# A change to a kernel

A Trainium2 kernel in raw Bass. Each change is traced through the code before it is run; then its result is given, and at the end why.

## The inputs

From the reference program:

~~~python
kernel_name = 'mk_adj_preln_d2_adj_r2_c246d4'
~~~

The reference program's inputs, by name, type and shape:

~~~text
x: float32 [32, 256, 512]
adj: float32 [256, 256]
L0_gnn_W_lang: float32 [512, 512]
L0_gnn_W_grav: float32 [512, 512]
L0_gnn_W_V: float32 [512, 512]
L0_gnn_W_O: float32 [512, 512]
L0_gnn_gate_logit: float32 []
L0_gnn_log_sigma: float32 []
L1_gnn_bias: float32 [512]
~~~

## The kernel

This version passes the check below. Parts that the changes do not touch are left out, as marked.

~~~python
from contextlib import ExitStack
import concourse.bass as bass
from concourse import mybir
F32 = mybir.dt.float32
F32R = mybir.dt.float32r
ALU = mybir.AluOpType
ACT = mybir.ActivationFunctionType
P = 128
LN_EPS = 1e-5
EPS = 1e-8
def adjacency_block(nc, x, adj, w_lang_t, w_grav_t, w_v, w_o_t, gate_logit, log_sigma, bias, out):
    B, N, D = x.shape
    DC = D // P
    NC = N // P
    GP = 2
    C = GP * NC
    PAIRS = B // GP
    assert (D, N) == (512, 256) and PAIRS % 2 == 0 and PAIRS >= 4 and DC == C == 4
    x_pairs = x.rearrange("(p g) (k r) d -> p r (g k) d", g=GP, r=P)
    out_pairs = out.rearrange("(p g) (k r) d -> p r (g k) d", g=GP, r=P)
    with ExitStack() as ctx:
        def sb(name, shape, dt=F32):
            return ctx.enter_context(nc.sbuf_tensor(name, shape, dt))
        def hi_lo(name, shape):
            return [sb(name + "_hi", shape, F32R), sb(name + "_lo", shape, F32R)]
        def sem(name):
            return ctx.enter_context(nc.semaphore(name))
        ring = [ctx.enter_context(nc.psum_tensor(f"ring{j}", [P, 512], F32)) for j in range(3)]
        rows = ctx.enter_context(nc.psum_tensor("rows", [P, GP, N], F32))
        gram_l = [ctx.enter_context(nc.psum_tensor(f"gram_l{b}", [P, NC, N], F32)) for b in range(GP)]
        gram_g = [ctx.enter_context(nc.psum_tensor(f"gram_g{b}", [P, NC, N], F32)) for b in range(GP)]
        k_turned = gram_l
        PLACES = [(name, j) for name in ("zl_lo", "zg_lo", "x1_ready", "v_lo") for j in range(4)]
        TURNS_AND_OUTPUTS = [("hT_lo", 0), ("hT_lo", 1), ("out_ready", 0), ("hT_lo", 2), ("out_ready", 1), ("hT_lo", 3),
                             ("out_ready", 2), ("out_ready", 3)]
        H_TURNED = {0: gram_l[0], 1: gram_l[1], 3: gram_l[0]}
# ... lines 37 to 50 left out
        w_lang = hi_lo("w_lang", [P, DC, D])
        w_grav = hi_lo("w_grav", [P, DC, D])
        w_vo = hi_lo("w_vo", [P, DC, D])
        x_in = [sb(f"x_in{i}", [P, C, D]) for i in range(2)]
        x1 = sb("x1", [P, C, D])
        h = sb("h", [P, C, D])
        hT = hi_lo("hT", [P, DC, C * P])
        zl_parts = sb("zl_parts", [P, 2, DC, C * P], F32R)
        zg_parts = sb("zg_parts", [P, 2, DC, C * P], F32R)
        zl = [zl_parts[:, 1], zl_parts[:, 0]]
        zg = [zg_parts[:, 1], zg_parts[:, 0]]
# ... lines 62 to 65 left out
        blocks_l = sb("blocks_l", [P, GP, 2, P])
        blocks_g = sb("blocks_g", [P, GP, 2, P])
        kT = [hi_lo(f"kT{b}", [P, NC, N]) for b in range(GP)]
        h1s = hi_lo("h1s", [P, C, D])
# ... lines 70 to 74 left out
        st0, st1 = sb("st0", [P, C, 6]), sb("st1", [P, C, 6])
        mv0, mv1 = sb("mv0", [P, C, 2]), sb("mv1", [P, C, 2])
        ve0, rs0, nm0 = col("ve0"), col("rs0"), col("nm0")
        ve1, rs1, nm1 = col("ve1"), col("rs1"), col("nm1")
        nrm2, nrm2c, rn, sq = col("nrm2"), col("nrm2c"), col("rn"), col("sq")
        rn_s = [col("rn_hi", dt=F32R), col("rn_lo", dt=F32R)]
        sq_s = [col("sq_hi", dt=F32R), col("sq_lo", dt=F32R)]
# ... lines 82 to 97 left out
        S = {n: sem(n) for n in names}
        def after(eng, name, per, p, n):
            value = per * p + n
            if isinstance(value, int) and value <= 0:
                return
            eng.wait_ge(S[name], value)
        def standing_alone(eng):
            eng.sem_inc(S["wait_carrier"], 1)
        f = lambda t: t.bitcast(F32)
        def pairs(eng, one_pair):
            one_pair(0, 0, first=True)
            with eng.Fori(0, (PAIRS - 2) // 2) as turn:
                one_pair(2 * turn + 1, 1)
                one_pair(2 * turn + 2, 0)
            one_pair(PAIRS - 1, 1, last=True)
        def ring_bank(name, j):
            if name == "hT_lo" and j in H_TURNED:
                return H_TURNED[j][:].rearrange("p k n -> p (k n)")
            return ring[place_of(name, j) % 3][:]
        flat = lambda bank: bank[:].rearrange("p k n -> p (k n)")
        LAST = {
            ("x1_ready", 0): (flat(gram_g[0]), ("y_lin", GP, PAIRS - 1, 1)),
            ("x1_ready", 1): (flat(gram_g[1]), ("y_lin", GP, PAIRS - 1, 2)),
            ("x1_ready", 2): (ring_bank("out_ready", 1), ("out_ready", C, PAIRS - 1, 2)),
            ("x1_ready", 3): (ring_bank("out_ready", 2), ("out_ready", C, PAIRS - 1, 3)),
            ("out_ready", 0): (ring_bank("out_ready", 3), ("out_ready", C, PAIRS - 1, 4)),
            ("out_ready", 1): (flat(rows), ("sqb", 1, PAIRS - 1, 1)),
            ("out_ready", 2): (flat(gram_l[0]), ("kT_lo", GP, PAIRS - 1, 1)),
            ("out_ready", 3): (flat(gram_l[1]), ("kT_lo", GP, PAIRS - 1, 2)),
        }
        def result_bank(name, j, p):
            return LAST[name, j][0] if isinstance(p, int) and p == PAIRS - 1 else ring_bank(name, j)
        block = ctx.enter_context(nc.Block())
        @block.sync
        def _(sp):
            def load(p, par, c):
                sp.dma_start(x_in[par][:, c, :], x_pairs[p][:, c, :]).then_inc(S[f"ld_x_{c}"], 16)
            for c in range(C):
                load(0, 0, c)
# ... lines 137 to 144 left out
            sp.dma_start(raw_o[:], by_rows(w_o_t)).then_inc(S["ld_wo"], 16)
            sp.wait_ge(S["c_wv_lo"], 1)
            for c in range(C):
                load(1, 1, c)
            def store(q, c):
                after(sp, "out_ready", C, q + 1, c + 1)
                sp.dma_start(out_pairs[q][:, c, :], x1[:, c, :]).then_inc(S[f"st_out_{c}"], 16)
            def one_pair(p, par, first=False, last=False):
                if not first:
                    for c in range(C):
                        if not last:
                            after(sp, "x_moved", C, p - 1, c + 1)
                            load(p + 1, 1 - par, c)
                    for c in range(C):
                        store(p - 1, c)
            pairs(sp, one_pair)
            for c in range(C):
                store(PAIRS - 1, c)
            for c in range(C):
                sp.wait_ge(S[f"st_out_{c}"], 16 + 16 * PAIRS)
        @block.tensor
        def _(pe):
            def product(dst, lhs, rhs, terms, then=None):
                todo = [(lhs(a, t), rhs(b, t)) for t in range(terms) for a, b in ((0, 0), (0, 1), (1, 0))]
                for n, (l, r) in enumerate(todo):
                    mm = pe.matmul(dst, l, r, start=(n == 0), stop=(n == len(todo) - 1))
                if then is not None:
                    mm.then_inc(S[then], 1)
# ... lines 173 to 193 left out
            def project_z(p, reader, w, done, split=None):
                for j in range(DC):
                    dst = bank(reader, j, p)
                    if split is not None:
                        pe.wait_ge(S[split], j + 1)
                    product(dst, lambda a, t: w[a][:, t, j * P:(j + 1) * P], lambda b, t: hT[b][:, t, :], DC, done)
            def project_v(p, js, first):
                for j in js:
                    dst = bank("v_lo", j, p, ("c_vo_lo", 0, 0, DC) if first and j < 3 else None)
                    product(dst, lambda a, t: hT[a][:, t, j * P:(j + 1) * P], lambda b, t: w_vo[b][:, t, :], DC, "mm_v")
# ... lines 204 to 208 left out
                    mm = pe.matmul(dst[b][:, 1, :], z[0][:, t, (c + 1) * P:(c + 2) * P],
                                   parts[:, :, t, (c + 1) * P:(c + 2) * P], start=(t == 0), stop=(t == DC - 1))
                mm.then_inc(S[done], 1)
            def mirror(p, dst, blocks, copied, done):
                for b in range(GP):
                    after(pe, copied, GP, p, b + 1)
                    pe.matmul(dst[b][:, 1, P:2 * P], blocks[:, b, 1, :], ident[:], is_transpose=True,
                              start=False, stop=True, skip_group_check=True)
                    pe.transpose(dst[b][:, 1, 0:P], blocks[:, b, 0, :], ident[:]).then_inc(S[done], 1)
            def spread(done):
                for a in range(2):
                    mm = pe.matmul(rows[:].rearrange("p a n -> p (a n)"), ones_r[:], diag[a][:].rearrange("p c r -> p (c r)"),
                                   start=(a == 0), stop=(a == 1))
                mm.then_inc(S[done], 1)
            def turn_k(q, bs=range(GP)):
                for b in bs:
                    after(pe, "k_ready", GP, q, b + 1)
                    for m in range(NC):
                        for k in range(NC):
                            mm = pe.transpose(k_turned[b][:, m, k * P:(k + 1) * P], kl[b][:, k, m * P:(m + 1) * P], ident[:])
                    mm.then_inc(S["mm_kt"], 1)
            def last_bank(name, j):
                dst, read = LAST[name, j]
                after(pe, *read)
                return dst
            def attend(p, js=range(C)):
                for j in js:
                    b, k = divmod(j, NC)
                    dst = last_bank("x1_ready", j) if isinstance(p, int) and p == PAIRS else bank("x1_ready", j, p)
                    after(pe, "kT_lo", GP, p - 1, b + 1)
                    product(dst, lambda a, t: kT[b][a][:, t, k * P:(k + 1) * P], lambda a, t: v[a][:, NC * b + t, :], NC, "mm_o")
            def convolve_chunk(p, j, prior=None):
                b, m = divmod(j, NC)
                dst = last_bank("out_ready", j) if isinstance(p, int) and p == PAIRS else bank("out_ready", j, p, prior)
                after(pe, "h1_lo", C, p - 1, NC * (b + 1))
                product(dst, lambda a, t: adj2[a][:, t, m * P:(m + 1) * P], lambda a, t: h1s[a][:, NC * b + t, :], NC, "mm_l")
            def one_pair(p, par, first=False, last=False):
                after(pe, "hT_lo", DC, p, DC)
                if first:
                    project_z(p, "zl_lo", w_lang, "mm_zl", "c_lang_lo")
# ... lines 249 to 257 left out
                    turn_k(p - 1)
                    project_z(p, "zg_lo", w_grav, "mm_zg")
                    attend(p)
                after(pe, "zl_lo", DC, p, DC)
                for b in range(GP):
                    gram(gram_l, zl, zl_parts, b, "mm_gl")
                after(pe, "zg_lo", DC, p, DC)
                for b in range(GP):
                    after(pe, "y_lin", GP, p - 1, b + 1)
                    gram(gram_g, zg, zg_parts, b, "mm_gg")
                mirror(p, gram_l, blocks_l, "blocks_l_out", "mm_fix_l")
                project_v(p, (0,), first)
                mirror(p, gram_g, blocks_g, "blocks_g_out", "mm_fix_g")
# ... lines 271 to 276 left out
                spread("mm_bcg")
                project_v(p, (3,), first)
                for name, j in TURNS_AND_OUTPUTS:
                    if name == "hT_lo" and not last:
                        turn_h_chunk(p, j)
                    if name == "out_ready" and not first:
                        convolve_chunk(p, j, ("v_lo", C, p, C - 1) if last and j == 3 else None)
            pe.wait_ge(S["c_ident"], 2)
            for j in range(C):
                turn_h_chunk(-1, j)
            pe.wait_ge(S["c_ones"], 3)
            pairs(pe, one_pair)
            for b in range(GP):
                turn_k(PAIRS - 1, (b,))
                attend(PAIRS, (NC * b, NC * b + 1))
            for j in range(C):
                convolve_chunk(PAIRS, j)
        @block.scalar
        def _(act):
            def round_hi(dst, src, done):
                act.activation(dst, src, ACT.Copy).then_inc(S[done], 1)
            def split_hi(p, made, place, dst, done, js=range(4)):
                for j in js:
                    after(act, made, 4, p, j + 1)
                    round_hi(dst[0][:, j, :], ring_bank(place, j), done)
            def normalise_h(p, par):
# ... lines 303 to 306 left out
                for c in range(C):
                    act.activation(h[:, c, :], x_in[par][:, c, :], ACT.Relu, bias=nm0[:, c:c + 1],
                                   scale=rs0[:, c:c + 1]).then_inc(S["h_ready"], 1)
            def normalise_h1(q, cs=range(C), half=0):
                after(act, "norm1", 1, q, half + 1)
                for c in cs:
                    act.activation(h1s[0][:, c, :], x1[:, c, :], ACT.Relu, bias=nm1[:, c:c + 1],
                                   scale=rs1[:, c:c + 1]).then_inc(S["h1_hi"], 1)
            def copy_blocks(p, g, blocks, made, done):
                for b in range(GP):
                    after(act, made, GP, p, b + 1)
                    act.activation(blocks[:, b].rearrange("p a n -> p (a n)"),
                                   g[b][:].rearrange("p k n -> p (k n)")[:, P:3 * P], ACT.Copy).then_inc(S[done], 1)
            def copy_sq_rows(p):
                after(act, "mm_bcg", 1, p, 1)
                act.activation(sq_b[:], rows[:], ACT.Copy).then_inc(S["sqb"], 1)
            def gauss(q, b):
                after(act, "y_dist", C, q, NC * (b + 1))
                act.activation(kg[b][:], kg[b][:], ACT.Exp, scale=scal[:, NEG_INV:NEG_INV + 1]).then_inc(S["kg_exp"], 1)
            def scale_g(q, b):
                after(act, "col_g", 3 * GP, q, 3 * (b + 1))
                for k in range(NC):
                    c = NC * b + k
                    act.activation(kg[b][:, k, :], kg[b][:, k, :], ACT.Copy, scale=fac_g[:, c:c + 1]).then_inc(S["kg_scaled"], 1)
            def kernel_hi(q, bs=range(GP)):
                for b in bs:
                    after(act, "mm_kt", GP, q, b + 1)
                    round_hi(kT[b][0][:], k_turned[b][:], "kT_hi")
            normalise_h(0, 0)
            split_hi(0, "mm_t", "hT_lo", hT, "hT_hi")
            act.wait_ge(S["ld_small"], 48)
            act.activation(scal[:, E_GATE:E_GATE + 1], scal[:, GATE:GATE + 1], ACT.Exp, scale=-1.0).then_inc(S["c_exp"], 1)
            act.activation(scal[:, SIGMA:SIGMA + 1], scal[:, LSIG:LSIG + 1], ACT.Exp).then_inc(S["c_exp"], 1)
            act.wait_ge(S["ld_grav"], 16)
            round_hi(w_grav[0][:], raw_grav[:], "c_grav_hi")
            def one_pair(p, par, first=False, last=False):
                q = p - 1
                if first:
                    split_hi(p, "mm_zl", "zl_lo", zl, "zl_hi", (0, 1))
                    act.wait_ge(S["ld_wv"], 16)
                    round_hi(wv_s[0][:], raw_v[:], "c_wv_hi")
                    split_hi(p, "mm_zl", "zl_lo", zl, "zl_hi", (2, 3))
                    act.wait_ge(S["ld_wo"], 16)
                    round_hi(wo_s[0][:], raw_o[:], "c_wo_hi")
                    split_hi(p, "mm_zg", "zg_lo", zg, "zg_hi")
                    split_hi(0, "mm_wvo", "x1_ready", w_vo, "c_vo_hi")
                    copy_blocks(p, gram_l, blocks_l, "mm_gl", "blocks_l_out")
                    copy_blocks(p, gram_g, blocks_g, "mm_gg", "blocks_g_out")
                else:
                    gauss(q, 0)
                    gauss(q, 1)
                    split_hi(p, "mm_zl", "zl_lo", zl, "zl_hi", (0,))
                    scale_g(q, 0)
                    split_hi(p, "mm_zl", "zl_lo", zl, "zl_hi", (1,))
                    scale_g(q, 1)
                    split_hi(p, "mm_zl", "zl_lo", zl, "zl_hi", (2, 3))
                    kernel_hi(q)
                    split_hi(p, "mm_zg", "zg_lo", zg, "zg_hi")
                    copy_blocks(p, gram_l, blocks_l, "mm_gl", "blocks_l_out")
                    normalise_h1(q)
                    copy_blocks(p, gram_g, blocks_g, "mm_gg", "blocks_g_out")
                split_hi(p, "mm_v", "v_lo", v, "v_hi", (0, 1))
                if not last:
                    normalise_h(p + 1, 1 - par)
                split_hi(p, "mm_v", "v_lo", v, "v_hi", (2,))
                copy_sq_rows(p)
                split_hi(p, "mm_v", "v_lo", v, "v_hi", (3,))
                if not last:
                    split_hi(p + 1, "mm_t", "hT_lo", hT, "hT_hi")
            pairs(act, one_pair)
            last_pair = PAIRS - 1
            gauss(last_pair, 0)
            gauss(last_pair, 1)
            scale_g(last_pair, 0)
            kernel_hi(last_pair, (0,))
            scale_g(last_pair, 1)
            kernel_hi(last_pair, (1,))
            for b in range(GP):
                normalise_h1(last_pair, (NC * b, NC * b + 1), half=b)
        @block.vector
        def _(dve):
            def rest_lo(dst, src, hi, done):
                dve.tensor_tensor(dst, src, f(hi), ALU.subtract).then_inc(S[done], 1)
            def split_lo(p, made, place, dst, done, js=range(4)):
                for j in js:
                    after(dve, made, 4, p, j + 1)
                    rest_lo(dst[1][:, j, :], ring_bank(place, j), dst[0][:, j, :], done)
# ... lines 394 to 396 left out
            def load_statistics(p, par, cs):
                for c in cs:
                    after(dve, f"ld_x_{c}", 16, p, 16)
                    statistics(x_in[par], st0, "stat0", (c,))
            def mean_variance(p, st, mv, made, var, cs=range(C)):
                after(dve, made, C, p, cs[-1] + 1)
                standing_alone(dve)
                for c in cs:
                    dve.bn_aggr(mv[:, c, :], st[:, c, :]).then_inc(S[var], 1)
            def shift(p, mv, rs, nm, rstd, norm, cs=range(C), half=0):
                after(dve, rstd, 2, p, 2 * half + 2)
                at = slice(cs[0], cs[-1] + 1)
                dve.scalar_tensor_tensor(out=nm[:, at], in0=mv[:, at, 0], scalar=-1.0, in1=rs[:, at],
                                         op0=ALU.mult, op1=ALU.mult).then_inc(S[norm], 1)
            def complete(p, g, blocks, made, done):
                for b in range(GP):
                    after(dve, made, GP, p, b + 1)
                    block_11 = g[b][:, 1, P:2 * P]
                    dve.tensor_tensor(block_11, block_11, blocks[:, b, 1, :], ALU.add).then_inc(S[done], 1)
# ... lines 416 to 475 left out
            def kernel_lo(q, bs=range(GP)):
                for b in bs:
                    after(dve, "kT_hi", GP, q, b + 1)
                    rest_lo(kT[b][1][:], k_turned[b][:], kT[b][0][:], "kT_lo")
            def residual(q, cs=range(C)):
                for c in cs:
                    after(dve, "mm_o", C, q, c + 1)
                    after(dve, "x_moved", C, q, c + 1)
                    dve.tensor_tensor(x1[:, c, :], x1[:, c, :], result_bank("x1_ready", c, q), ALU.add).then_inc(S["x1_ready"], 1)
                    after(dve, "x1_ready", C, q, c + 1)
                    statistics(x1, st1, "stat1", (c,))
            def affine_h1(q, cs=range(C), half=0):
                after(dve, "norm1", 1, q, half + 1)
                for c in cs:
                    dve.tensor_scalar(h[:, c, :], x1[:, c, :], rs1[:, c:c + 1], nm1[:, c:c + 1],
                                      ALU.mult, ALU.add).then_inc(S["h1_f"], 1)
            def split_h1(q, cs=range(C)):
                for c in cs:
                    after(dve, "h1_f", C, q, c + 1)
                    after(dve, "h1_hi", C, q, c + 1)
                    dve.scalar_tensor_tensor(out=h1s[1][:, c, :], in0=h[:, c, :], scalar=0.0, in1=f(h1s[0][:, c, :]),
                                             op0=ALU.max, op1=ALU.subtract).then_inc(S["h1_lo"], 1)
            def finish(q, cs=range(C)):
                for c in cs:
                    after(dve, "x1_bias", C, q, c + 1)
                    after(dve, "mm_l", C, q, c + 1)
                    dve.tensor_tensor(x1[:, c, :], x1[:, c, :], result_bank("out_ready", c, q), ALU.add).then_inc(S["out_ready"], 1)
            dve.sem_inc(S["out_ready"], C)
            for c in range(C):
# ... lines 505 to 540 left out
            for n, step in enumerate(steps):
                step().then_inc(S["c_col"], 1)
                dve.wait_ge(S["c_col"], n + 1)
            def one_pair(p, par, first=False, last=False):
                q = p - 1
                if first:
                    split_lo(p, "zl_hi", "zl_lo", zl, "zl_lo", (0, 1))
# ... lines 548 to 556 left out
                    shift(1, mv0, rs0, nm0, "rstd0", "norm0")
                    dve.wait_ge(S["c_mask"], 2)
                else:
                    distance(q, 0)
                    distance(q, 1)
                    split_lo(p, "zl_hi", "zl_lo", zl, "zl_lo", (0,))
                    sum_gauss(q, 0)
                    sum_gauss(q, 1)
                    split_lo(p, "zl_hi", "zl_lo", zl, "zl_lo", (1,))
                    mix(q, 0)
                    mix(q, 1)
                    split_lo(p, "zl_hi", "zl_lo", zl, "zl_lo", (2, 3))
                    kernel_lo(q)
                    split_lo(p, "zg_hi", "zg_lo", zg, "zg_lo", (0, 1))
                    if not last:
                        load_statistics(p + 1, 1 - par, (0, 1))
                    split_lo(p, "zg_hi", "zg_lo", zg, "zg_lo", (2,))
                    if not last:
                        load_statistics(p + 1, 1 - par, (2, 3))
                        mean_variance(p + 1, st0, mv0, "stat0", "var0")
                    split_lo(p, "zg_hi", "zg_lo", zg, "zg_lo", (3,))
                    if not last:
                        shift(p + 1, mv0, rs0, nm0, "rstd0", "norm0")
                    residual(q)
                    mean_variance(q, st1, mv1, "stat1", "var1")
                    shift(q, mv1, rs1, nm1, "rstd1", "norm1")
# ... lines 583 to 596 left out
                split_lo(p, "v_hi", "v_lo", v, "v_lo", (1,))
                factor_l(p)
                split_lo(p, "v_hi", "v_lo", v, "v_lo", (2,))
                if last:
                    distance(p, 0)
                    distance(p, 1)
                split_lo(p, "v_hi", "v_lo", v, "v_lo", (3,))
                if last:
                    sum_gauss(p, 0)
                    mix(p, 0)
                    finish(q, (0, 1))
                    sum_gauss(p, 1)
                    finish(q, (2,))
                    mix(p, 1)
                    finish(q, (3,))
                else:
                    for name, j in TURNS_AND_OUTPUTS:
                        if name == "hT_lo":
                            split_lo(p + 1, "hT_hi", "hT_lo", hT, "hT_lo", (j,))
                        elif not first:
                            finish(q, (j,))
            pairs(dve, one_pair)
            last_pair = PAIRS - 1
            kernel_lo(last_pair, (0,))
            kernel_lo(last_pair, (1,))
            half = [(0, 1), (2, 3)]
            residual(last_pair, half[0])
            mean_variance(last_pair, st1, mv1, "stat1", "var1", half[0])
            residual(last_pair, (2,))
            shift(last_pair, mv1, rs1, nm1, "rstd1", "norm1", half[0], 0)
            residual(last_pair, (3,))
            mean_variance(last_pair, st1, mv1, "stat1", "var1", half[1])
            affine_h1(last_pair, half[0], 0)
            split_h1(last_pair, half[0])
            shift(last_pair, mv1, rs1, nm1, "rstd1", "norm1", half[1], 1)
            affine_h1(last_pair, half[1], 1)
            split_h1(last_pair, half[1])
            finish(last_pair)
        @block.gpsimd
        def _(pool):
            def rstd(p, mv, ve, rs, var, done, cs=range(C), half=0):
                at = slice(cs[0], cs[-1] + 1)
                after(pool, var, C, p, cs[-1] + 1)
                standing_alone(pool)
                pool.tensor_scalar(ve[:, at], mv[:, at, 1], LN_EPS, None, ALU.add).then_inc(S[done], 1)
                after(pool, done, 2, p, 2 * half + 1)
                pool.tensor_tensor(rs[:, at], ve[:, at], neg_half[:, at], ALU.pow).then_inc(S[done], 1)
# ... lines 644 to 651 left out
                    pool.tensor_tensor(diag[a][:], ident[:].unsqueeze(1).broadcast_to([P, C, P]),
                                       f(parts[a][:]).unsqueeze(2).broadcast_to([P, C, P]), ALU.mult).then_inc(S[done], 1)
            def add_bias(q, cs=range(C)):
                for c in cs:
                    after(pool, "h1_lo", C, q, c + 1)
                    pool.tensor_tensor(x1[:, c, :], x1[:, c, :], bias_b[:], ALU.add).then_inc(S["x1_bias"], 1)
            def inverse_norms(p):
                after(pool, "dg_l", C, p, C)
                standing_alone(pool)
# ... lines 661 to 663 left out
                pool.tensor_tensor(rn[:], nrm2c[:], neg_half[:], ALU.pow).then_inc(S["rn_ready"], 1)
                after(pool, "rn_ready", 1, p, 1)
                diagonal_tiles(p, rn, rn_s, "rn_split", "diag_l", "mm_bcg", p - 1)
            def move_x(q, par):
                for c in range(C):
                    after(pool, f"st_out_{c}", 16, q, 16)
                    if c == 0:
                        after(pool, "h_ready", C, q, C)
                    standing_alone(pool)
                    pool.tensor_copy(x1[:, c, :], x_in[par][:, c, :]).then_inc(S["x_moved"], 1)
# ... lines 674 to 683 left out
            for k in range(NC):
                pool.affine_select(out=mask[:, k, :], in_=adj_raw[:, k, :], compare_op=ALU.not_equal, fill=0.0,
                                   base=k * P, pattern=[[-1, N]], channel_multiplier=1).then_inc(S["c_mask"], 1)
            def one_pair(p, par, first=False, last=False):
                q = p - 1
                if not first:
                    move_x(q, 1 - par)
                if not last:
                    rstd(p + 1, mv0, ve0, rs0, "var0", "rstd0")
                if not first:
                    rstd(q, mv1, ve1, rs1, "var1", "rstd1")
                inverse_norms(p)
                after(pool, "dg_g", C, p, C)
                diagonal_tiles(p, sq, sq_s, "sq_split", "diag_g", "mm_bcl", p)
                if not first:
                    add_bias(q)
            pairs(pool, one_pair)
            move_x(PAIRS - 1, 1)
            for b in range(GP):
                rstd(PAIRS - 1, mv1, ve1, rs1, "var1", "rstd1", (NC * b, NC * b + 1), half=b)
            add_bias(PAIRS - 1)
def kernel(**inputs):
    import numpy as _np
    import concourse.bacc as _bacc
# ... lines 708 to 721 left out
    args = [nc.dram_tensor("in_" + name, a.shape, F32, kind="ExternalInput").ap() for name, a in arrays.items()]
    out = nc.dram_tensor("out", arrays["x"].shape, F32, kind="ExternalOutput").ap()
# ... lines 724 to 727 left out
~~~

## The check

Each version is built for the chip and then run in the instruction-level simulator with its race detector on. The run must end, and the outputs must be finite and agree with the reference within bounds. A version can fail by a data race, a semaphore race, a deadlock, NaN or inf, wrong values, a read of memory that it has not written, or a refusal by the build. The simulator fills memory that was never written with NaN and refuses most reads of bytes that still belong to an earlier tile. The race detector takes semaphore waits and drains, with what follows from them, as order. Queue order serves between TensorE's matmuls and transposes, except in the row-tile case below; on another engine it does not order a compute instruction's write after an earlier compute instruction's read, whatever the distance. It also counts as data races, when nothing orders them, two engines on one PSUM bank and 32-partition quadrant, reads included; two matmuls from different row tiles of one tiling mode into one bank and quadrant; and two Pool instructions in which different Q7 cores both read or both write the same 16 partitions, the cores being counted from each operand's start partition. A wait on an engine's compute instruction covers its earlier compute instructions. Most reads of SBUF or PSUM bytes last written under another tensor's name are refused, padding included.

## Change 1, to the kernel above

~~~diff
--- before.py
+++ after.py
@@ -104,29 +104,34 @@
         def standing_alone(eng):
             eng.sem_inc(S["wait_carrier"], 1)
         f = lambda t: t.bitcast(F32)
-        def pairs(eng, one_pair):
+        def pairs(eng, one_pair, last_pair):
             one_pair(0, 0, first=True)
             with eng.Fori(0, (PAIRS - 2) // 2) as turn:
                 one_pair(2 * turn + 1, 1)
                 one_pair(2 * turn + 2, 0)
-            one_pair(PAIRS - 1, 1, last=True)
+            last_pair()
         def ring_bank(name, j):
             if name == "hT_lo" and j in H_TURNED:
                 return H_TURNED[j][:].rearrange("p k n -> p (k n)")
             return ring[place_of(name, j) % 3][:]
+        LAST = PAIRS - 1
         flat = lambda bank: bank[:].rearrange("p k n -> p (k n)")
-        LAST = {
-            ("x1_ready", 0): (flat(gram_g[0]), ("y_lin", GP, PAIRS - 1, 1)),
-            ("x1_ready", 1): (flat(gram_g[1]), ("y_lin", GP, PAIRS - 1, 2)),
-            ("x1_ready", 2): (ring_bank("out_ready", 1), ("out_ready", C, PAIRS - 1, 2)),
-            ("x1_ready", 3): (ring_bank("out_ready", 2), ("out_ready", C, PAIRS - 1, 3)),
-            ("out_ready", 0): (ring_bank("out_ready", 3), ("out_ready", C, PAIRS - 1, 4)),
-            ("out_ready", 1): (flat(rows), ("sqb", 1, PAIRS - 1, 1)),
-            ("out_ready", 2): (flat(gram_l[0]), ("kT_lo", GP, PAIRS - 1, 1)),
-            ("out_ready", 3): (flat(gram_l[1]), ("kT_lo", GP, PAIRS - 1, 2)),
+        LAST_BANKS = {
+            ("x1_ready", 0): (flat(gram_g[0]), ("y_lin", GP, LAST, 1)),
+            ("x1_ready", 1): (flat(gram_g[1]), ("y_lin", GP, LAST, 2)),
+            ("x1_ready", 2): (flat(gram_l[0]), ("kT_lo", GP, LAST, 1)),
+            ("x1_ready", 3): (flat(gram_l[1]), ("kT_lo", GP, LAST, 2)),
+            ("out_ready", 0): (flat(rows), ("sqb", 1, LAST, 1)),
+            ("out_ready", 1): (ring_bank("out_ready", 1), ("out_ready", C, LAST, 2)),
+            ("out_ready", 2): (flat(gram_g[0]), ("x1_ready", C, LAST, 1)),
+            ("out_ready", 3): (flat(gram_g[1]), ("x1_ready", C, LAST, 2)),
         }
-        def result_bank(name, j, p):
-            return LAST[name, j][0] if isinstance(p, int) and p == PAIRS - 1 else ring_bank(name, j)
+        def is_last(q):
+            return isinstance(q, int) and q == LAST
+        def result_bank(name, j, q):
+            return LAST_BANKS[name, j][0] if is_last(q) else ring_bank(name, j)
+        def x1_of(q):
+            return x_in[LAST % 2] if is_last(q) else x1
         block = ctx.enter_context(nc.Block())
         @block.sync
         def _(sp):
@@ -148,18 +153,19 @@
                 load(1, 1, c)
             def store(q, c):
                 after(sp, "out_ready", C, q + 1, c + 1)
-                sp.dma_start(out_pairs[q][:, c, :], x1[:, c, :]).then_inc(S[f"st_out_{c}"], 16)
-            def one_pair(p, par, first=False, last=False):
+                sp.dma_start(out_pairs[q][:, c, :], x1_of(q)[:, c, :]).then_inc(S[f"st_out_{c}"], 16)
+            def one_pair(p, par, first=False):
                 if not first:
                     for c in range(C):
-                        if not last:
-                            after(sp, "x_moved", C, p - 1, c + 1)
-                            load(p + 1, 1 - par, c)
+                        after(sp, "x_moved", C, p - 1, c + 1)
+                        load(p + 1, 1 - par, c)
                     for c in range(C):
                         store(p - 1, c)
-            pairs(sp, one_pair)
-            for c in range(C):
-                store(PAIRS - 1, c)
+            def last_pair():
+                for q in (LAST - 1, LAST):
+                    for c in range(C):
+                        store(q, c)
+            pairs(sp, one_pair, last_pair)
             for c in range(C):
                 sp.wait_ge(S[f"st_out_{c}"], 16 + 16 * PAIRS)
         @block.tensor
@@ -209,6 +215,17 @@
                     mm = pe.matmul(dst[b][:, 1, :], z[0][:, t, (c + 1) * P:(c + 2) * P],
                                    parts[:, :, t, (c + 1) * P:(c + 2) * P], start=(t == 0), stop=(t == DC - 1))
                 mm.then_inc(S[done], 1)
+            def grams_l(p):
+                after(pe, "zl_lo", DC, p, DC)
+                for b in range(GP):
+                    if is_last(p):
+                        after(pe, "kT_lo", GP, p - 1, b + 1)
+                    gram(gram_l, zl, zl_parts, b, "mm_gl")
+            def grams_g(p, bs=range(GP)):
+                after(pe, "zg_lo", DC, p, DC)
+                for b in bs:
+                    after(pe, "y_lin", GP, p - 1, b + 1)
+                    gram(gram_g, zg, zg_parts, b, "mm_gg")
             def mirror(p, dst, blocks, copied, done):
                 for b in range(GP):
                     after(pe, copied, GP, p, b + 1)
@@ -227,22 +244,26 @@
                         for k in range(NC):
                             mm = pe.transpose(k_turned[b][:, m, k * P:(k + 1) * P], kl[b][:, k, m * P:(m + 1) * P], ident[:])
                     mm.then_inc(S["mm_kt"], 1)
-            def last_bank(name, j):
-                dst, read = LAST[name, j]
+            def free_bank(name, j, p):
+                if is_last(p) and (name, j) == ("out_ready", 3):
+                    return bank(name, j, p, ("v_lo", C, p, 3))
+                if not is_last(p - 1):
+                    return bank(name, j, p)
+                dst, read = LAST_BANKS[name, j]
                 after(pe, *read)
                 return dst
             def attend(p, js=range(C)):
                 for j in js:
                     b, k = divmod(j, NC)
-                    dst = last_bank("x1_ready", j) if isinstance(p, int) and p == PAIRS else bank("x1_ready", j, p)
+                    dst = free_bank("x1_ready", j, p)
                     after(pe, "kT_lo", GP, p - 1, b + 1)
                     product(dst, lambda a, t: kT[b][a][:, t, k * P:(k + 1) * P], lambda a, t: v[a][:, NC * b + t, :], NC, "mm_o")
-            def convolve_chunk(p, j, prior=None):
+            def convolve(p, j):
                 b, m = divmod(j, NC)
-                dst = last_bank("out_ready", j) if isinstance(p, int) and p == PAIRS else bank("out_ready", j, p, prior)
+                dst = free_bank("out_ready", j, p)
                 after(pe, "h1_lo", C, p - 1, NC * (b + 1))
                 product(dst, lambda a, t: adj2[a][:, t, m * P:(m + 1) * P], lambda a, t: h1s[a][:, NC * b + t, :], NC, "mm_l")
-            def one_pair(p, par, first=False, last=False):
+            def one_pair(p, par, first=False):
                 after(pe, "hT_lo", DC, p, DC)
                 if first:
                     project_z(p, "zl_lo", w_lang, "mm_zl", "c_lang_lo")
@@ -258,13 +279,8 @@
                     turn_k(p - 1)
                     project_z(p, "zg_lo", w_grav, "mm_zg")
                     attend(p)
-                after(pe, "zl_lo", DC, p, DC)
-                for b in range(GP):
-                    gram(gram_l, zl, zl_parts, b, "mm_gl")
-                after(pe, "zg_lo", DC, p, DC)
-                for b in range(GP):
-                    after(pe, "y_lin", GP, p - 1, b + 1)
-                    gram(gram_g, zg, zg_parts, b, "mm_gg")
+                grams_l(p)
+                grams_g(p)
                 mirror(p, gram_l, blocks_l, "blocks_l_out", "mm_fix_l")
                 project_v(p, (0,), first)
                 mirror(p, gram_g, blocks_g, "blocks_g_out", "mm_fix_g")
@@ -277,20 +293,43 @@
                 spread("mm_bcg")
                 project_v(p, (3,), first)
                 for name, j in TURNS_AND_OUTPUTS:
-                    if name == "hT_lo" and not last:
+                    if name == "hT_lo":
                         turn_h_chunk(p, j)
-                    if name == "out_ready" and not first:
-                        convolve_chunk(p, j, ("v_lo", C, p, C - 1) if last and j == 3 else None)
+                    elif not first:
+                        convolve(p, j)
+            def last_pair():
+                after(pe, "hT_lo", DC, LAST, DC)
+                project_z(LAST, "zl_lo", w_lang, "mm_zl")
+                turn_k(LAST - 1)
+                project_z(LAST, "zg_lo", w_grav, "mm_zg")
+                grams_l(LAST)
+                grams_g(LAST, (0,))
+                mirror(LAST, gram_l, blocks_l, "blocks_l_out", "mm_fix_l")
+                grams_g(LAST, (1,))
+                attend(LAST, (0,))
+                mirror(LAST, gram_g, blocks_g, "blocks_g_out", "mm_fix_g")
+                attend(LAST, (1, 2))
+                after(pe, "diag_l", 2, LAST, 2)
+                spread("mm_bcl")
+                attend(LAST, (3,))
+                project_v(LAST, (0,), False)
+                after(pe, "kl_sum", C, LAST, C)
+                after(pe, "diag_g", 2, LAST, 2)
+                spread("mm_bcg")
+                project_v(LAST, (1, 2, 3), False)
+                convolve(LAST, 0)
+                turn_k(LAST)
+                convolve(LAST, 1)
+                attend(PAIRS)
+                convolve(LAST, 2)
+                convolve(LAST, 3)
+                for j in range(C):
+                    convolve(PAIRS, j)
             pe.wait_ge(S["c_ident"], 2)
             for j in range(C):
                 turn_h_chunk(-1, j)
             pe.wait_ge(S["c_ones"], 3)
-            pairs(pe, one_pair)
-            for b in range(GP):
-                turn_k(PAIRS - 1, (b,))
-                attend(PAIRS, (NC * b, NC * b + 1))
-            for j in range(C):
-                convolve_chunk(PAIRS, j)
+            pairs(pe, one_pair, last_pair)
         @block.scalar
         def _(act):
             def round_hi(dst, src, done):
@@ -309,8 +348,10 @@
                                    scale=rs0[:, c:c + 1]).then_inc(S["h_ready"], 1)
             def normalise_h1(q, cs=range(C), half=0):
                 after(act, "norm1", 1, q, half + 1)
+                if is_last(q):
+                    after(act, "mm_l", C, q - 1, cs[-1] + 1)
                 for c in cs:
-                    act.activation(h1s[0][:, c, :], x1[:, c, :], ACT.Relu, bias=nm1[:, c:c + 1],
+                    act.activation(h1s[0][:, c, :], x1_of(q)[:, c, :], ACT.Relu, bias=nm1[:, c:c + 1],
                                    scale=rs1[:, c:c + 1]).then_inc(S["h1_hi"], 1)
             def copy_blocks(p, g, blocks, made, done):
                 for b in range(GP):
@@ -339,8 +380,19 @@
             act.activation(scal[:, SIGMA:SIGMA + 1], scal[:, LSIG:LSIG + 1], ACT.Exp).then_inc(S["c_exp"], 1)
             act.wait_ge(S["ld_grav"], 16)
             round_hi(w_grav[0][:], raw_grav[:], "c_grav_hi")
-            def one_pair(p, par, first=False, last=False):
+            def second_half_k(p):
                 q = p - 1
+                gauss(q, 0)
+                gauss(q, 1)
+                split_hi(p, "mm_zl", "zl_lo", zl, "zl_hi", (0,))
+                scale_g(q, 0)
+                split_hi(p, "mm_zl", "zl_lo", zl, "zl_hi", (1,))
+                scale_g(q, 1)
+                split_hi(p, "mm_zl", "zl_lo", zl, "zl_hi", (2, 3))
+                kernel_hi(q)
+                split_hi(p, "mm_zg", "zg_lo", zg, "zg_hi")
+                copy_blocks(p, gram_l, blocks_l, "mm_gl", "blocks_l_out")
+            def one_pair(p, par, first=False):
                 if first:
                     split_hi(p, "mm_zl", "zl_lo", zl, "zl_hi", (0, 1))
                     act.wait_ge(S["ld_wv"], 16)
@@ -353,36 +405,33 @@
                     copy_blocks(p, gram_l, blocks_l, "mm_gl", "blocks_l_out")
                     copy_blocks(p, gram_g, blocks_g, "mm_gg", "blocks_g_out")
                 else:
-                    gauss(q, 0)
-                    gauss(q, 1)
-                    split_hi(p, "mm_zl", "zl_lo", zl, "zl_hi", (0,))
-                    scale_g(q, 0)
-                    split_hi(p, "mm_zl", "zl_lo", zl, "zl_hi", (1,))
-                    scale_g(q, 1)
-                    split_hi(p, "mm_zl", "zl_lo", zl, "zl_hi", (2, 3))
-                    kernel_hi(q)
-                    split_hi(p, "mm_zg", "zg_lo", zg, "zg_hi")
-                    copy_blocks(p, gram_l, blocks_l, "mm_gl", "blocks_l_out")
-                    normalise_h1(q)
+                    second_half_k(p)
+                    normalise_h1(p - 1)
                     copy_blocks(p, gram_g, blocks_g, "mm_gg", "blocks_g_out")
                 split_hi(p, "mm_v", "v_lo", v, "v_hi", (0, 1))
-                if not last:
-                    normalise_h(p + 1, 1 - par)
+                normalise_h(p + 1, 1 - par)
                 split_hi(p, "mm_v", "v_lo", v, "v_hi", (2,))
                 copy_sq_rows(p)
                 split_hi(p, "mm_v", "v_lo", v, "v_hi", (3,))
-                if not last:
-                    split_hi(p + 1, "mm_t", "hT_lo", hT, "hT_hi")
-            pairs(act, one_pair)
-            last_pair = PAIRS - 1
-            gauss(last_pair, 0)
-            gauss(last_pair, 1)
-            scale_g(last_pair, 0)
-            kernel_hi(last_pair, (0,))
-            scale_g(last_pair, 1)
-            kernel_hi(last_pair, (1,))
-            for b in range(GP):
-                normalise_h1(last_pair, (NC * b, NC * b + 1), half=b)
+                split_hi(p + 1, "mm_t", "hT_lo", hT, "hT_hi")
+            def last_pair():
+                second_half_k(LAST)
+                copy_blocks(LAST, gram_g, blocks_g, "mm_gg", "blocks_g_out")
+                split_hi(LAST, "mm_v", "v_lo", v, "v_hi", (0,))
+                copy_sq_rows(LAST)
+                normalise_h1(LAST - 1, (0, 1))
+                split_hi(LAST, "mm_v", "v_lo", v, "v_hi", (1,))
+                gauss(LAST, 0)
+                gauss(LAST, 1)
+                split_hi(LAST, "mm_v", "v_lo", v, "v_hi", (2,))
+                normalise_h1(LAST - 1, (2, 3))
+                scale_g(LAST, 0)
+                scale_g(LAST, 1)
+                split_hi(LAST, "mm_v", "v_lo", v, "v_hi", (3,))
+                kernel_hi(LAST)
+                for b in range(GP):
+                    normalise_h1(LAST, (NC * b, NC * b + 1), half=b)
+            pairs(act, one_pair, last_pair)
         @block.vector
         def _(dve):
             def rest_lo(dst, src, hi, done):
@@ -478,16 +527,18 @@
                     after(dve, "kT_hi", GP, q, b + 1)
                     rest_lo(kT[b][1][:], k_turned[b][:], kT[b][0][:], "kT_lo")
             def residual(q, cs=range(C)):
+                x1 = x1_of(q)
                 for c in cs:
                     after(dve, "mm_o", C, q, c + 1)
-                    after(dve, "x_moved", C, q, c + 1)
+                    if not is_last(q):
+                        after(dve, "x_moved", C, q, c + 1)
                     dve.tensor_tensor(x1[:, c, :], x1[:, c, :], result_bank("x1_ready", c, q), ALU.add).then_inc(S["x1_ready"], 1)
                     after(dve, "x1_ready", C, q, c + 1)
                     statistics(x1, st1, "stat1", (c,))
             def affine_h1(q, cs=range(C), half=0):
                 after(dve, "norm1", 1, q, half + 1)
                 for c in cs:
-                    dve.tensor_scalar(h[:, c, :], x1[:, c, :], rs1[:, c:c + 1], nm1[:, c:c + 1],
+                    dve.tensor_scalar(h[:, c, :], x1_of(q)[:, c, :], rs1[:, c:c + 1], nm1[:, c:c + 1],
                                       ALU.mult, ALU.add).then_inc(S["h1_f"], 1)
             def split_h1(q, cs=range(C)):
                 for c in cs:
@@ -496,6 +547,7 @@
                     dve.scalar_tensor_tensor(out=h1s[1][:, c, :], in0=h[:, c, :], scalar=0.0, in1=f(h1s[0][:, c, :]),
                                              op0=ALU.max, op1=ALU.subtract).then_inc(S["h1_lo"], 1)
             def finish(q, cs=range(C)):
+                x1 = x1_of(q)
                 for c in cs:
                     after(dve, "x1_bias", C, q, c + 1)
                     after(dve, "mm_l", C, q, c + 1)
@@ -541,7 +593,19 @@
             for n, step in enumerate(steps):
                 step().then_inc(S["c_col"], 1)
                 dve.wait_ge(S["c_col"], n + 1)
-            def one_pair(p, par, first=False, last=False):
+            def second_half_k(p):
+                q = p - 1
+                distance(q, 0)
+                distance(q, 1)
+                split_lo(p, "zl_hi", "zl_lo", zl, "zl_lo", (0,))
+                sum_gauss(q, 0)
+                sum_gauss(q, 1)
+                split_lo(p, "zl_hi", "zl_lo", zl, "zl_lo", (1,))
+                mix(q, 0)
+                mix(q, 1)
+                split_lo(p, "zl_hi", "zl_lo", zl, "zl_lo", (2, 3))
+                kernel_lo(q)
+            def one_pair(p, par, first=False):
                 q = p - 1
                 if first:
                     split_lo(p, "zl_hi", "zl_lo", zl, "zl_lo", (0, 1))
@@ -557,26 +621,14 @@
                     shift(1, mv0, rs0, nm0, "rstd0", "norm0")
                     dve.wait_ge(S["c_mask"], 2)
                 else:
-                    distance(q, 0)
-                    distance(q, 1)
-                    split_lo(p, "zl_hi", "zl_lo", zl, "zl_lo", (0,))
-                    sum_gauss(q, 0)
-                    sum_gauss(q, 1)
-                    split_lo(p, "zl_hi", "zl_lo", zl, "zl_lo", (1,))
-                    mix(q, 0)
-                    mix(q, 1)
-                    split_lo(p, "zl_hi", "zl_lo", zl, "zl_lo", (2, 3))
-                    kernel_lo(q)
+                    second_half_k(p)
                     split_lo(p, "zg_hi", "zg_lo", zg, "zg_lo", (0, 1))
-                    if not last:
-                        load_statistics(p + 1, 1 - par, (0, 1))
+                    load_statistics(p + 1, 1 - par, (0, 1))
                     split_lo(p, "zg_hi", "zg_lo", zg, "zg_lo", (2,))
-                    if not last:
-                        load_statistics(p + 1, 1 - par, (2, 3))
-                        mean_variance(p + 1, st0, mv0, "stat0", "var0")
+                    load_statistics(p + 1, 1 - par, (2, 3))
+                    mean_variance(p + 1, st0, mv0, "stat0", "var0")
                     split_lo(p, "zg_hi", "zg_lo", zg, "zg_lo", (3,))
-                    if not last:
-                        shift(p + 1, mv0, rs0, nm0, "rstd0", "norm0")
+                    shift(p + 1, mv0, rs0, nm0, "rstd0", "norm0")
                     residual(q)
                     mean_variance(q, st1, mv1, "stat1", "var1")
                     shift(q, mv1, rs1, nm1, "rstd1", "norm1")
@@ -597,41 +649,59 @@
                 split_lo(p, "v_hi", "v_lo", v, "v_lo", (1,))
                 factor_l(p)
                 split_lo(p, "v_hi", "v_lo", v, "v_lo", (2,))
-                if last:
-                    distance(p, 0)
-                    distance(p, 1)
                 split_lo(p, "v_hi", "v_lo", v, "v_lo", (3,))
-                if last:
-                    sum_gauss(p, 0)
-                    mix(p, 0)
-                    finish(q, (0, 1))
-                    sum_gauss(p, 1)
-                    finish(q, (2,))
-                    mix(p, 1)
-                    finish(q, (3,))
-                else:
-                    for name, j in TURNS_AND_OUTPUTS:
-                        if name == "hT_lo":
-                            split_lo(p + 1, "hT_hi", "hT_lo", hT, "hT_lo", (j,))
-                        elif not first:
-                            finish(q, (j,))
-            pairs(dve, one_pair)
-            last_pair = PAIRS - 1
-            kernel_lo(last_pair, (0,))
-            kernel_lo(last_pair, (1,))
-            half = [(0, 1), (2, 3)]
-            residual(last_pair, half[0])
-            mean_variance(last_pair, st1, mv1, "stat1", "var1", half[0])
-            residual(last_pair, (2,))
-            shift(last_pair, mv1, rs1, nm1, "rstd1", "norm1", half[0], 0)
-            residual(last_pair, (3,))
-            mean_variance(last_pair, st1, mv1, "stat1", "var1", half[1])
-            affine_h1(last_pair, half[0], 0)
-            split_h1(last_pair, half[0])
-            shift(last_pair, mv1, rs1, nm1, "rstd1", "norm1", half[1], 1)
-            affine_h1(last_pair, half[1], 1)
-            split_h1(last_pair, half[1])
-            finish(last_pair)
+                for name, j in TURNS_AND_OUTPUTS:
+                    if name == "hT_lo":
+                        split_lo(p + 1, "hT_hi", "hT_lo", hT, "hT_lo", (j,))
+                    elif not first:
+                        finish(q, (j,))
+            def last_pair():
+                before = LAST - 1
+                v_lo = lambda j: split_lo(LAST, "v_hi", "v_lo", v, "v_lo", (j,))
+                second_half_k(LAST)
+                split_lo(LAST, "zg_hi", "zg_lo", zg, "zg_lo")
+                complete(LAST, gram_l, blocks_l, "mm_fix_l", "fixed_l")
+                diagonals(LAST, 0, gram_l, nrm2, "fixed_l", "dg_l")
+                for b in range(GP):
+                    mask_cosine(LAST, b)
+                residual(before, (0,))
+                complete(LAST, gram_g, blocks_g, "mm_fix_g", "fixed_g")
+                diagonals(LAST, 1, gram_g, sq, "fixed_g", "dg_g")
+                residual(before, (1, 2))
+                sum_cosine(LAST)
+                residual(before, (3,))
+                mean_variance(before, st1, mv1, "stat1", "var1")
+                factor_l(LAST)
+                v_lo(0)
+                shift(before, mv1, rs1, nm1, "rstd1", "norm1")
+                distance(LAST, 0)
+                distance(LAST, 1)
+                v_lo(1)
+                sum_gauss(LAST, 0)
+                sum_gauss(LAST, 1)
+                affine_h1(before)
+                v_lo(2)
+                mix(LAST, 0)
+                mix(LAST, 1)
+                split_h1(before, (0, 1))
+                v_lo(3)
+                kernel_lo(LAST)
+                split_h1(before, (2, 3))
+                finish(before, (0, 1))
+                residual(LAST, (0, 1))
+                mean_variance(LAST, st1, mv1, "stat1", "var1", (0, 1))
+                residual(LAST, (2,))
+                shift(LAST, mv1, rs1, nm1, "rstd1", "norm1", (0, 1), 0)
+                residual(LAST, (3,))
+                mean_variance(LAST, st1, mv1, "stat1", "var1", (2, 3))
+                affine_h1(LAST, (0, 1), 0)
+                split_h1(LAST, (0, 1))
+                finish(before, (2, 3))
+                shift(LAST, mv1, rs1, nm1, "rstd1", "norm1", (2, 3), 1)
+                affine_h1(LAST, (2, 3), 1)
+                split_h1(LAST, (2, 3))
+                finish(LAST)
+            pairs(dve, one_pair, last_pair)
         @block.gpsimd
         def _(pool):
             def rstd(p, mv, ve, rs, var, done, cs=range(C), half=0):
@@ -652,6 +722,7 @@
                     pool.tensor_tensor(diag[a][:], ident[:].unsqueeze(1).broadcast_to([P, C, P]),
                                        f(parts[a][:]).unsqueeze(2).broadcast_to([P, C, P]), ALU.mult).then_inc(S[done], 1)
             def add_bias(q, cs=range(C)):
+                x1 = x1_of(q)
                 for c in cs:
                     after(pool, "h1_lo", C, q, c + 1)
                     pool.tensor_tensor(x1[:, c, :], x1[:, c, :], bias_b[:], ALU.add).then_inc(S["x1_bias"], 1)
@@ -664,6 +735,9 @@
                 pool.tensor_tensor(rn[:], nrm2c[:], neg_half[:], ALU.pow).then_inc(S["rn_ready"], 1)
                 after(pool, "rn_ready", 1, p, 1)
                 diagonal_tiles(p, rn, rn_s, "rn_split", "diag_l", "mm_bcg", p - 1)
+            def square_norms(p):
+                after(pool, "dg_g", C, p, C)
+                diagonal_tiles(p, sq, sq_s, "sq_split", "diag_g", "mm_bcl", p)
             def move_x(q, par):
                 for c in range(C):
                     after(pool, f"st_out_{c}", 16, q, 16)
@@ -684,24 +758,28 @@
             for k in range(NC):
                 pool.affine_select(out=mask[:, k, :], in_=adj_raw[:, k, :], compare_op=ALU.not_equal, fill=0.0,
                                    base=k * P, pattern=[[-1, N]], channel_multiplier=1).then_inc(S["c_mask"], 1)
-            def one_pair(p, par, first=False, last=False):
+            def one_pair(p, par, first=False):
                 q = p - 1
                 if not first:
                     move_x(q, 1 - par)
-                if not last:
-                    rstd(p + 1, mv0, ve0, rs0, "var0", "rstd0")
+                rstd(p + 1, mv0, ve0, rs0, "var0", "rstd0")
                 if not first:
                     rstd(q, mv1, ve1, rs1, "var1", "rstd1")
                 inverse_norms(p)
-                after(pool, "dg_g", C, p, C)
-                diagonal_tiles(p, sq, sq_s, "sq_split", "diag_g", "mm_bcl", p)
+                square_norms(p)
                 if not first:
                     add_bias(q)
-            pairs(pool, one_pair)
-            move_x(PAIRS - 1, 1)
-            for b in range(GP):
-                rstd(PAIRS - 1, mv1, ve1, rs1, "var1", "rstd1", (NC * b, NC * b + 1), half=b)
-            add_bias(PAIRS - 1)
+            def last_pair():
+                before = LAST - 1
+                move_x(before, 0)
+                inverse_norms(LAST)
+                square_norms(LAST)
+                rstd(before, mv1, ve1, rs1, "var1", "rstd1")
+                add_bias(before)
+                for b in range(GP):
+                    rstd(LAST, mv1, ve1, rs1, "var1", "rstd1", (NC * b, NC * b + 1), half=b)
+                add_bias(LAST)
+            pairs(pool, one_pair, last_pair)
 def kernel(**inputs):
     import numpy as _np
     import concourse.bacc as _bacc
~~~

### Trace

1. The diff in order:
- `pairs` takes `last_pair`. `LAST` becomes PAIRS-1 (odd), and the old table becomes `LAST_BANKS` with other banks. `x1_of` puts the last pair's residual in `x_in[1]`.
- SP: stores use `x1_of`, and the last pair only stores.
- PE: `grams_l`, `grams_g` and `free_bank` are new. The last pair mixes gram, mirror, attend, spread, `project_v`, `convolve` and `turn_k`.
- ACT: the last `normalise_h1` waits on `mm_l`, and a new last order covers `v_hi`, `kg` and `kT`.
- DVE: the residual skips `x_moved` for the last pair, with a new last order over `x1`, `h`, `st1`, `mv1` and `nm1`.
- Pool: `move_x(LAST)` goes, and `rstd(before)` moves after `square_norms`.

2. Ring banks. `place_of` and `bank` are left out or partly so. A rotation of the 16 `PLACES`, then out 0, hT 2, out 1, out 2, out 3, fits the printed `prior`. It gives x1_ready 2,0,1,2; v 0,1,2,0; out 1,0,1,2. With no turns in the last pair, out 3 (bank 2) follows v 2, so `("v_lo", C, p, 3)` is the right count. The last pair's PE order keeps zl, zg, attend 0..3, v 0..3, out 0..3. Inserting `attend(PAIRS)` between out 1 and out 2 uses only gram banks. No ring place is taken out of turn.

3. `LAST_BANKS`, one by one:
- x1_ready 0 and 1 go to gram_g after `y_lin` 2·LAST+1, +2.
- x1_ready 2 and 3 go to gram_l after `kT_lo`, the last reader of `k_turned`.
- out 0 goes to `rows` after `sqb`. Its other reader is the DVE sum, which PE has waited for by `kl_sum` before `spread("mm_bcg")`.
- out 1 waits `out_ready` 4·LAST+2. The initial `sem_inc(..., C)` plus 4(LAST-1)+2 from `finish(before,(0,1))` gives exactly that.
- out 2 and 3 wait `x1_ready` 4·LAST+1, +2, the residual reads of gram_g.
`result_bank` names the same banks to the reader.

4. Can gram_l be overwritten while `kernel_lo(before)` reads it, attend having moved behind it? `grams_l` adds `after(pe, "kT_lo", GP, p - 1, b + 1)` for the last pair, per bank. gram_g keeps `y_lin`. `turn_k(LAST)` waits `k_ready`, which covers DVE's earlier diagonals and masks.

5. Is `x_in[1]` free? `load(LAST, 1, c)` is issued by SP in pair LAST-1. DVE waited for it in `load_statistics`. DVE's own statistics reads are covered by the `stat0` wait. ACT's `normalise_h(LAST)` read precedes `h_ready`, the turns and `hT_lo`, on which the last products rest. No later load targets slot 1. Pool's bias add waits `h1_lo`, finish waits `x1_bias`, and the store waits `out_ready` 4·PAIRS+c+1. The skipped `x_moved` wait guarded only the copy into `x1`. `move_x(before, 0)` reads slot 0, right for even LAST-1.

6. Deadlock, first half of the last pair. PE turns k(before) after zl, and DVE's mix comes before its zl 2,3 splits as in the loop. Mirror l needs `blocks_l_out`, the end of ACT's `second_half_k`. Attend 0 needs zg reads, and attend 1 and 2 likewise. `spread("mm_bcl")` needs Pool's `diag_l`, from `dg_l`, which DVE issues before `residual(before,(0,))`. Attend 3 needs x1_ready 0, already done. DVE's sum stands between residual 2 and 3, and PE issues mm_bcl before attend 3. v 0 needs residual 1. mm_bcg needs `kl_sum` and `diag_g`, and Pool gets there without `rstd(before)`. No cycle shows.

7. Deadlock, second half. `shift(before)` needs Pool's rstd, from `mean_variance(before)` just earlier. ACT does sqb, normalise 0,1, v 1, gauss; DVE does shift, distance, v_lo 1, `sum_gauss`. ACT's v 2, normalise 2,3 and `scale_g` meet DVE's `v_lo(2)` and mix. `convolve(LAST,0)` needs `h1_lo` 4·before+2, from `split_h1(before,(0,1))` before `v_lo(3)`. `turn_k(LAST)` needs mix, already passed. `convolve(LAST,1)` needs v_lo 3, which DVE issues before `kernel_lo`. `attend(PAIRS)` needs only `kT_lo` and `y_lin`. Out 2 needs finish(before,0), which waits `mm_l` 1 and `x1_bias`; Pool is at `add_bias(before)` by then. ACT's second last half waits `mm_l` 4·before+4, and PE reaches it without any `h1_lo` of LAST. The order is satisfiable.

8. Does `normalise_h1(LAST)` overwrite `h1s` still read by convolve(LAST)? Half 0 waits `mm_l` 4·before+2. Chunks 0,1 are read only by b=0, outputs 0,1. Half 1 waits 4. DVE's low parts follow `h1_hi`. Closed by the two added waits.

9. `v`: `attend(LAST,(3,))` is queued before `project_v(LAST,(0,))`, so `mm_v` covers attend's reads before ACT rewrites v. `attend(PAIRS)` waits `kT_lo`, issued after `v_lo(3)` on DVE. That covers v low and, through `v_hi`, v high. kT is rewritten only after `mm_kt` of `turn_k(LAST)`, itself behind attend(LAST).

10. DVE self-hazards, where queue order is not enough:
- `h`: `affine_h1(LAST,(0,1))` overwrites what `split_h1(before)` read. `finish(before,(0,1))` waited `x1_bias`, which follows Pool's `h1_lo` wait. For 2,3, `finish(before,(2,3))` comes first.
- `st1`: the before aggregates were covered by the `rstd1` wait in shift, since Pool waited `var1`.
- `mv1`: shift's read is covered by the `norm1` wait in `affine_h1(before)`.
- `nm1`: ACT's reads are covered by `h1_hi`, DVE's by `h1_f`.
- `rs1`, written by Pool for LAST: `add_bias(before)` waited every `h1_lo`.
All are ordered.

11. Counts: `rstd1` for LAST is 2·LAST+2 and +4, `norm1` is LAST+1 and +2, `var1` goes by halves. `st_out` ends at 16+16·PAIRS. `is_last` is false on loop expressions and on p=0.

12. `distance`, `factor_l`, `mask_cosine`, `sum_cosine` and `diagonals` are partly left out. `factor_l(LAST)` now runs before `v_lo(0)`, and its own waits cannot be checked. The printed producers precede it. The new operand `x_in[1]` is fp32 in SBUF; Pool touches no PSUM, as the Trainium skill requires. Space does not grow.

13. Weighing: no fault follows from the printed lines. The riskiest access is the last `normalise_h1` writing `h1s` while the previous pair's convolutions run; `after(act, "mm_l", C, q - 1, cs[-1] + 1)` closes it. Next is gram_l, closed by the wait in `grams_l`. What remains is the hidden helpers in their new places. The forecast is a pass.

Verdict before the run: it passes the check (chance of passing: 84 in 100).

### Result

The version passed the check.

## Why change 1 passed

A near version deadlocked:

~~~text
DeadlockException: Deadlock detected!
simulate(): machine quiescent with 11 timeline(s) still parked — deadlock:
  The program has branches, so an instruction said to be still to come may never run.
  Core 0: PE is stuck at I-1671 (EventSemaphore, just before kernel.py:176): hT_lo (Sem143) is 64 and must be >= 67. Everything found on this core that adds to it has run; DVE I-2729 (TensorTensor, kernel.py:436) is the last in program order.
  Core 0: SP is stuck at I-218 (DMACopy, kernel.py:156): out_ready (Sem196) is 63 and must be >= 64. DVE I-2980 (TensorTensor, kernel.py:552) would add 1, but DVE is stuck at it; 4 more instructions would add to it.
[cut]
~~~

From that version to this one:

~~~diff
--- before.py
+++ after.py
@@ -246,4 +246,6 @@
                     mm.then_inc(S["mm_kt"], 1)
             def free_bank(name, j, p):
+                if is_last(p) and (name, j) == ("out_ready", 3):
+                    return bank(name, j, p, ("v_lo", C, p, 3))
                 if not is_last(p - 1):
                     return bank(name, j, p)
~~~

The tightest place is the ring bank of the last pair's fourth convolution. In earlier pairs `("out_ready", 3)` follows the turn `("hT_lo", 2)` in its ring bank. The last pair turns nothing, so the bank's previous user is `v_lo` chunk 2. The override `return bank(name, j, p, ("v_lo", C, p, 3))` in `free_bank` states that, as the passing kernel's `prior` did through `("v_lo", C, p, C - 1)`.

The near version lacks only that override, so `bank` falls back on its default predecessor. PE then waits for `hT_lo` of at least 67. The value 64 is 4·16, so PAIRS is 16 and LAST is 15, and 67 = 4·16 + 3 is chunk 2 of a pair 16 that does not exist. DVE's final `hT_lo` increment has run.

The other stuck engines in the printed part of the message fit. `out_ready` at 63 is the initial 4, plus 4·14, plus three finishes of pair 14. The fourth, DVE I-2980, likely waits for the `mm_l` of the convolution that PE never issues. SP's 64 = 4·15 + 4 is the store of chunk 3 of pair 14.

The rule, from code and message: a wait must name a count that some increment still reaches. `bank`'s body is left out; its default is inferred from the 67.

On a chip. No chip run of this version is shown, and a pass in the simulator leaves that open.

The trace in hindsight. The forecast was right. Step 2 decided it: the rotation it inferred puts `hT_lo` 2, `v_lo` 2 and `out_ready` 3 in ring bank 2, and it found the count 3 right for a last pair without turns. The near version's 67 confirms `hT_lo` 2 as the default predecessor, which rested on the left-out `place_of` and `bank`. Step 13 ranked `h1s` and `gram_l` as riskiest; those waits are sound in the code, but no run without them is shown. Step 3's claim that the DVE sum is the other reader of `rows`, and step 12's helpers, rested on left-out lines; the pass shows only that the simulator found no fault there.

To carry over. When a peeled last iteration drops some users of a rotating PSUM bank, recompute each remaining user's predecessor, and check that the awaited count is one that some increment still reaches.
